# A change to a kernel

A Trainium2 kernel in raw Bass. Each change is traced through the code before it is run; then its result is given, and at the end why.

## The inputs

From the reference program:

~~~python
kernel_name = 'mk_perceiver_d2_seqx_r4_4dc64f'
~~~

The reference program's inputs, by name, type and shape:

~~~text
x: float32 [16, 64, 256]
ctx_1024: float32 [16, 1601, 256]
L0_xattn_Wq: float32 [256, 256]
L0_xattn_bq: float32 [256]
L0_xattn_Wk: float32 [256, 256]
L0_xattn_bk: float32 [256]
L0_xattn_Wv: float32 [256, 256]
L0_xattn_bv: float32 [256]
L0_attn_in_proj_w: float32 [1024, 256]
L0_attn_in_proj_b: float32 [1024]
L0_attn_conv_w: float32 [512, 1, 4]
L0_attn_conv_b: float32 [512]
L0_attn_x_proj_w: float32 [48, 512]
L0_attn_dt_proj_w: float32 [512, 16]
L0_attn_dt_proj_b: float32 [512]
L0_attn_A_log: float32 [512, 16]
L0_attn_D_param: float32 [512]
L0_attn_out_proj_w: float32 [256, 512]
L0_attn_out_proj_b: float32 [256]
L0_ffn_W_fc: float32 [1024, 256]
L0_ffn_W_proj: float32 [256, 1024]
L1_xattn_Wq: float32 [256, 256]
L1_xattn_bq: float32 [256]
L1_xattn_Wk: float32 [256, 256]
L1_xattn_bk: float32 [256]
L1_xattn_Wv: float32 [256, 256]
L1_xattn_bv: float32 [256]
L1_xattn_Wo: float32 [256, 256]
L1_xattn_bo: float32 [256]
L1_attn_Wq: float32 [256, 256]
L1_attn_bq: float32 [256]
L1_attn_Wk: float32 [256, 256]
L1_attn_bk: float32 [256]
L1_attn_Wv: float32 [256, 256]
L1_attn_bv: float32 [256]
L1_attn_Wo: float32 [256, 256]
L1_attn_bo: float32 [256]
L1_attn_Wtq: float32 [2, 256]
L1_attn_btq: float32 [2]
L1_attn_Wfq: float32 [256, 2]
L1_attn_bfq: float32 [256]
L1_ffn_gate_w: float32 [256, 8]
L1_ffn_gate_b: float32 [8]
L1_ffn_w1: float32 [8, 256, 256]
L1_ffn_b1: float32 [8, 256]
L1_ffn_w2: float32 [8, 256, 256]
L1_ffn_b2: float32 [8, 256]
~~~

## The kernel

This version passes the check below. Parts that the changes do not touch are left out, as marked.

~~~python
from contextlib import ExitStack
import numpy as np
import concourse.bass as bass
# ... lines 4 to 9 stand in the diff
AX = mybir.AxisListType
P = 128
B, L, D = 16, 64, 256
LK = 1601
TOK = B * L
TILES = TOK // P
KD = D // P
HALF = 512
EPS = 1e-5
NEG = -3.0e38
ROWS = LK // P
# ... lines 21 to 24 left out
CH = DI // P
FF = 1024
FM = FF // P
H, DH = 16, 16
HG = P // DH
DV = DH + 1
# ... lines 31 to 42 left out
def tools(nc, ctx):
    def sb(name, shape, dt=F32):
        return ctx.enter_context(nc.sbuf_tensor(name, shape, dt))
    def ps(name, shape=(P, HALF), dt=F32):
        return ctx.enter_context(nc.psum_tensor(name, list(shape), dt))
    def sem(name):
        return ctx.enter_context(nc.semaphore(name))
    return sb, ps, sem
def col(k, name, i=0):
    a, _ = COLS[name]
    return k.cols[:, a + i:a + i + 1]
def rowvec(k, name):
    return k.rows[:, ROWV[name], :]
def layer_norm(nc, k, tag, loads=None):
    with ExitStack() as ctx:
        sb, ps, sem = tools(nc, ctx)
        mv = sb(f"{tag}_mv", [P, TILES, 2])
        veps = sb(f"{tag}_veps", [P, TILES])
        sd = sb(f"{tag}_sd", [P, TILES])
        rstd = sb(f"{tag}_rstd", [P, TILES])
        tp = [ps(f"{tag}_tp{i}") for i in range(4)]
        s_dve = sem(f"{tag}_dve")
        s_sd = sem(f"{tag}_sd_ready")
        s_xn = sem(f"{tag}_xn")
        s_tp = sem(f"{tag}_tp_done")
        s_ev = sem(f"{tag}_ev")
        block = ctx.enter_context(nc.Block())
# ... lines 70 to 72 left out
        def _(e):
# ... lines 74 to 85 left out
            e.tensor_scalar(veps[:, :], mv[:, :, 1], EPS, None, ALU.add).then_inc(s_dve, 1)
            e.wait_ge(s_sd, 1)
            e.reciprocal(rstd[:, :], sd[:, :]).then_inc(s_dve, 1)
            e.wait_ge(s_dve, base + 3)
            for t in range(TILES):
                e.tensor_scalar(k.xn[:, t, :], k.x[:, t, :], mv[:, t, 0:1], rstd[:, t:t + 1],
                                ALU.subtract, ALU.mult).then_inc(s_xn, 1)
        @block.scalar
        def _(e):
            e.wait_ge(s_dve, 3 if tag == "ln0" else 2)
            e.activation(sd[:, :], veps[:, :], ACT.Sqrt).then_inc(s_sd, 1)
            for t in range(TILES):
                e.wait_ge(s_tp, t + 1)
                e.activation(k.xT[:, :, t * P:(t + 1) * P],
                             tp[t % 4][:, 0:D].rearrange("p (c n) -> p c n", c=KD), ACT.Copy
                             ).then_inc(s_ev, 1)
        @block.tensor
        def _(e):
            if tag == "ln0":
                e.wait_ge(k.s_const, k.n_ident)
            for t in range(TILES):
                e.wait_ge(s_xn, t + 1)
# ... lines 108 to 112 left out
                i.then_inc(s_tp, 1)
def tile_stats(e, k, t):
    pick = (lambda a: a[:, t, :]) if isinstance(t, int) else (lambda a: a[:, bass.ds(t, 1), :].squeeze(1))
    return e.bn_stats(pick(k.stats), pick(k.x))
# ... lines 117 to 125 left out
def cross_attention(nc, k, loads):
    scale = 1.0 / float(D) ** 0.5
    with ExitStack() as ctx:
        sb, ps, sem = tools(nc, ctx)
        qT = k.xn[:, :, :].rearrange("p t d -> p (t d)").rearrange("p (c n) -> p c n", c=KD)
# ... lines 131 to 134 left out
        pT = sb("pT", [P, ROWS + 1, P])
        mx = sb("mx", [P, 1])
# ... lines 137 to 140 left out
        on = sb("on", [P, D])
        onT = sb("onT", [P, KD, P])
        S = ps("S", [P, 4 * HALF])
        tps = [ps(f"ptp{i}") for i in range(2)]
        O = ps("O")
        X = ps("X")
# ... lines 147 to 150 left out
        s_sc = sem("a_sc")
        s_m1 = sem("a_m1")
        s_mx = sem("a_mx")
        s_ex = sem("a_ex")
        s_tp = sem("a_tp")
        s_te = sem("a_te")
        s_pv = sem("a_pv")
        s_ri = sem("a_ri")
        s_on = sem("a_on")
        s_ot = sem("a_ot")
        s_oe = sem("a_oe")
        s_wv = sem("a_wv")
        s_xa = sem("a_xa")
        block = ctx.enter_context(nc.Block())
# ... lines 165 to 171 left out
        def _(e):
            load_rest(e, k)
            load_columns(e, k, 1, 1)
            load_rows(e, k, 1, 1)
            loads(e)
            for i in range(2, TILES):
                e.wait_ge(s_sc, i - 1)
                load_columns(e, k, i, i % 2)
                e.wait_ge(s_pv, i - 1)
                load_rows(e, k, i, i % 2)
# ... lines 182 to 201 left out
            def turn(i, g):
                if 4 * i + g >= 2:
                    e.wait_ge(s_te, 4 * i + g - 1)
                for c in groups[g]:
                    j = e.transpose(tps[g % 2][0:n_keys(c), (c % 4) * P:(c % 4 + 1) * P], prob[i % 2][:, keys(c)],
                                    k.ident[:, :])
                j.then_inc(s_tp, 1)
# ... lines 209 to 237 left out
            def project_out(i):
                e.wait_ge(s_oe, i + 1)
                for c in range(KD):
                    j = e.matmul(X[:, D:2 * D], onT[:, c, :], k.wv0[:, c, :], start=c == 0, stop=c == 1)
                j.then_inc(s_wv, 1)
# ... lines 243 to 353 left out
        sb, ps, sem = tools(nc, ctx)
# ... lines 355 to 370 left out
        s_xe = sem("m_xe")
# ... lines 372 to 377 left out
        s_st = sem("m_st")
        s_a = sem("m_a")
        block = ctx.enter_context(nc.Block())
# ... lines 381 to 384 left out
            def project(n):
                if n >= 4:
                    e.wait_ge(s_xp, min(n - 3, 8))
                    if n - 3 > 8:
                        e.wait_ge(s_rs, n - 3 - 8)
                c, h = xblocks[n % 8]
                for kt in range(KD):
                    i = e.matmul(zp[n % 4][:, :], k.w_in[:, kt, (n // 8 * CH + c) * P:(n // 8 * CH + c + 1) * P],
                                 k.xT[:, kt, h * HALF:(h + 1) * HALF], start=kt == 0, stop=kt == 1)
                i.then_inc(s_in, 1)
# ... lines 395 to 512 left out
        def _(e):
            for n, (c, h) in enumerate(xblocks[:5]):
                hs = slice(h * HALF, (h + 1) * HALF)
                e.wait_ge(s_dl, n + 1)
                e.tensor_tensor(m.du[:, c, hs], m.delta[:, c, hs], m.u[:, c, hs], ALU.mult)
        @block.sync
        def _(e):
            e.wait_ge(s_xe, 2)
            for w in range(2):
                e.dma_start(m.bc_dram[:, :, w, :].rearrange("h n t -> n h t"),
                            bc[32 + DS * w:32 + DS * (w + 1), :].rearrange("n (h t) -> n h t", h=2)).then_inc(s_st, 16)
            e.wait_ge(s_st, 32)
            for g in range(SLOTS):
                load_states(e, m, g)
# ... lines 527 to 537 left out
    rows = m.bc_dram[h, n:n + 2, :, :].rearrange("n w t -> (n w t)")
    e.dma_start(m.bcs[g % SLOTS][:, :, :, :].rearrange("p n w t -> p (n w t)"),
                rows.unsqueeze(0).to_broadcast([P, 4 * HALF])).then_inc(m.s_bc[g % SLOTS], 16)
def mamba_scan(nc, k, m):
    with ExitStack() as ctx:
        sb, ps, sem = tools(nc, ctx)
# ... lines 544 to 546 left out
        S = [k.xn[:, 4:8, :].rearrange("p t d -> p (t d)")] + [k.w_in[:, i, :] for i in range(2)]
# ... lines 548 to 552 left out
        s_z = sem("n_z")
# ... lines 554 to 564 left out
        s_xa = sem("n_xa")
        block = ctx.enter_context(nc.Block())
# ... lines 567 to 578 left out
        def _(e):
            for g in range(SLOTS, STEPS // 2):
                last = 2 * (g - SLOTS) + 2
                e.wait_ge(s_bu, last)
                e.wait_ge(s_hc, last - pooled_before(last))
                if pooled_before(last):
                    e.wait_ge(s_hp, pooled_before(last))
                load_states(e, m, g)
# ... lines 587 to 609 left out
            def weigh(s):
                e.wait_ge(s_h, s + 1)
                if pooled_before(s):
                    e.wait_ge(s_yp, pooled_before(s))
                e.tensor_tensor(hp[:, :, :], S[s % NS].rearrange("p (c n) -> p c n", c=2),
                                shared(slot(s)[:, s % 2, 1, :]), ALU.mult).then_inc(s_hp, 1)
# ... lines 616 to 638 left out
            def weigh(s):
                d = s - pooled_before(s)
                e.wait_ge(s_C, d + 1)
                e.wait_ge(s_h, s + 1)
                if d >= 2:
                    e.wait_ge(s_y, d - 1)
                e.tensor_tensor(hc[d % 2][:, :, :], S[s % NS].rearrange("p (c n) -> p c n", c=2),
                                shared(C[d % 2][:, :]), ALU.mult).then_inc(s_hc, 1)
# ... lines 647 to 668 left out
        def _(e):
# ... lines 670 to 696 left out
            for u, (h, cp) in enumerate(UNITS):
                if u:
                    e.wait_ge(s_yg, u)
                for j in range(2):
                    c = 2 * cp + j
                    e.matmul(Y[:, j, :], m.diagD[:, c, :], m.u[:, c, h * HALF:(h + 1) * HALF], start=True, stop=False,
                             skip_group_check=True)
# ... lines 704 to 721 left out
def spiking_ffn(nc, k):
    beta, thr, steps = 0.9, 1.0, 5
    with ExitStack() as ctx:
        sb, ps, sem = tools(nc, ctx)
        r_sb = [sb(f"r{i}", [P, HALF]) for i in range(2)]
        hT = sb("hT", [P, FM, TOK])
# ... lines 728 to 743 left out
        block = ctx.enter_context(nc.Block())
        blocks = [(m, h) for h in range(2) for m in range(FM)]
        @block.tensor
        def _(e):
# ... lines 748 to 768 left out
            e.wait_ge(k.s_w4, k.n_w4)
# ... lines 770 to 779 left out
        def _(e):
            for h in range(2):
# ... lines 782 to 787 left out
                for g in (2 * h, 2 * h + 1):
# ... lines 789 to 791 left out
                    e.activation(y[g % 2][:, :], yp[g % 2][:, :], ACT.Copy).then_inc(s_y, 1)
            for t in range(TILES):
# ... lines 794 to 796 left out
                e.activation(raw[t % 4][:, :], fp[t % 4][:, :], ACT.Copy).then_inc(s_ke, 1)
        @block.gpsimd
        def _(e):
            for n, (m, h) in enumerate(blocks):
                e.wait_ge(s_re, n + 1)
                r = r_sb[n % 2]
                e.tensor_tensor(hT[:, m, h * HALF:(h + 1) * HALF], r[:, :], r[:, :], ALU.mult).then_inc(s_h, 1)
# ... lines 804 to 811 left out
        def _(e):
# ... lines 813 to 825 left out
            for g in range(TILES // 2):
# ... lines 827 to 829 left out
                for s in range(1, steps):
# ... lines 831 to 833 left out
                    chain(e.scalar_tensor_tensor(nxt, cur, thr, drive[:, :], ALU.is_gt, ALU.subtract,
                                                 reverse1=True))
                    cur = nxt
                count(cur, False)
                x = k.x[:, 2 * g:2 * g + 2, :].rearrange("p t d -> p (t d)")
                e.wait_ge(s_d, n)
# ... lines 840 to 972 stand in the diff
        s_ot = sem("h_ot")
# ... lines 974 to 1108 stand in the diff
SLOTS_W = 4
ON_DVE = 2
HT = TILES // 2
def phase_and_experts(nc, k, out):
    scale = 1.0 / float(D) ** 0.5
    n_pairs = float(L * L)
    with ExitStack() as ctx:
        sb, ps, sem = tools(nc, ctx)
        qT = k.w_in
        kT = sb("k5T", [P, KD, TOK])
# ... lines 1119 to 1122 left out
        pT = sb("p5T", [P, TILES, P])
        cn = sb("cn", [P, TILES, D])
        diag, dd = (cn[:, HT * i:HT * (i + 1), :].rearrange("p t d -> p (t d)").rearrange(
            "p (g t n) -> p g t n", g=2, n=L) for i in range(2))
        dq = pT[:, :, :].rearrange("p t n -> p (t n)").rearrange("p (g t n) -> p g t n", g=2, n=L)
        dist = k.rows[:, 4:6, :].rearrange("p r d -> p (r d)").rearrange("p (t n) -> p t n", n=L)
        dev = sb("dev", [P, TILES, L])[:, :, :]
        small = sb("small", [P, 8, TILES])
        rowsum, mean, rowsq, var, std, thr, mx, tot = (small[:, i, :] for i in range(8))
        ri = sb("ri5", [P, TILES])
        ok = sb("ok", [P, TILES, L])
        ady = sb("ady", [P, TILES, L])
        sm = sb("sm5", [P, TILES, L])
        pb = k.w_out[:, :, :].rearrange("p c (t n) -> p (c t) n", n=P)
# ... lines 1137 to 1141 left out
        bias = sb("bias5", [P, D])
        mv = sb("mv5", [P, TILES, 2])
        veps = sb("veps5", [P, TILES])
        sd = sb("sd5", [P, TILES])
        rstd = sb("rstd5", [P, TILES])
# ... lines 1147 to 1154 left out
        BK = [ps(f"BK{i}") for i in range(8)]
# ... lines 1156 to 1159 left out
        s_z = sem("p_z")
# ... lines 1161 to 1163 left out
        s_st = sem("e_st")
        s_ln = sem("e_ln")
        s_sd = sem("e_sd")
        s_xn = sem("e_xn")
        s_tp = sem("e_tp")
# ... lines 1169 to 1180 left out
        block = ctx.enter_context(nc.Block())
# ... lines 1182 to 1194 left out
        for table, steps in ((pe_at, pe_steps), (ac_at, ac_steps), (ve_at, ve_steps)):
# ... lines 1196 to 1220 left out
        def _(e):
# ... lines 1222 to 1232 left out
            def project(n):
                w, m, h = n // 4, n // 2 % 2, n % 2
                ac(("v", 4 + n) if n < 4 else ("qk", n - 4))
                for c in range(KD):
                    i = e.matmul(BK[n % 4][:, :], k.w5[w][:, c, m * P:(m + 1) * P],
                                 k.xT[:, c, h * HALF:(h + 1) * HALF], start=c == 0, stop=c == 1)
                done(i, ("qk", n))
# ... lines 1240 to 1267 left out
            def turn(h):
                ac(("exp", h))
                for u, t in enumerate(tiles_of(h)):
                    i = e.transpose(BK[4 + h][:, u * P:(u + 1) * P], pb[:, t, :], k.ident[:, :])
                done(i, ("pT", h))
# ... lines 1273 to 1451 left out
            def move_normed(h):
                for u, t in enumerate(tiles_of(h)):
                    e.wait_ge(s_tp, t + 1)
                    src = BK[6 + u % 2][:, 0:D].rearrange("p (c n) -> p c n", c=KD)
                    e.activation(k.x_hi[:, :, t * P:(t + 1) * P], src, ACT.Copy)
                    e.activation(k.xT[:, :, t * P:(t + 1) * P], src, ACT.Copy).then_inc(s_xh, 1)
            def root(h):
                e.wait_ge(s_ln, 3 * h + 2)
                e.activation(sd[:, HT * h:HT * (h + 1)], veps[:, HT * h:HT * (h + 1)], ACT.Sqrt).then_inc(s_sd, 1)
# ... lines 1461 to 1498 left out
        def _(e):
            e.memset(pb[:, :, :], 0.0).then_inc(s_z, 1)
            for j in range(ON_DVE, 2 * E):
                e.wait_ge(s_hi, j + 1)
                e.tensor_tensor(k.w_lo[j // 2][:, j % 2, :, :], k.raw[j % SLOTS_W][:, :, :],
                                k.w_hi[j // 2][:, j % 2, :, :].bitcast(F32), ALU.subtract).then_inc(s_lp, 1)
        @block.vector
        def _(e):
# ... lines 1507 to 1566 left out
            chain(e.tensor_scalar(ok[:, :, :], ok[:, :, :], -NEG, NEG, ALU.mult, ALU.add), "add")
# ... lines 1568 to 1575 left out
            def denominators(h):
                ac(("exp", h))
                ts = slice(HT * h, HT * (h + 1))
                for b in range(2):
                    rows = slice(64 * b, 64 * b + 64)
# ... lines 1581 to 1598 left out
            def normalise(h):
                hs = slice(HT * h, HT * (h + 1))
# ... lines 1601 to 1606 left out
                e.wait_ge(s_sd, h + 1)
                e.reciprocal(rstd[:, hs], sd[:, hs]).then_inc(s_ln, 1)
                e.wait_ge(s_ln, 3 * h + 3)
                for t in tiles_of(h):
                    e.tensor_scalar(k.xn[:, t, :], k.x[:, t, :], mv[:, t, 0:1], rstd[:, t:t + 1],
                                    ALU.subtract, ALU.mult).then_inc(s_xn, 1)
# ... lines 1613 to 1618 left out
            def choose(h):
                hs = slice(HT * h, HT * (h + 1))
# ... lines 1621 to 1642 left out
                e.tensor_tensor(comb[:, hs, :], pick[0][:, hs, :], pick[1][:, hs, :], ALU.add).then_inc(s_t, 1)
# ... lines 1644 to 1669 left out
            done(e.tensor_copy(pT[:, 0:HT, :], BK[4][:, :].rearrange("p (t n) -> p t n", n=P)), ("pT", 0))
# ... lines 1671 to 1698 left out
def perceiver(nc, t, out):
    with ExitStack() as ctx:
        sb, ps, sem = tools(nc, ctx)
        k = Names()
        k.ctx, k.ctxT = t["ctx"], t["ctxT"]
        k.x = sb("x", [P, TILES, D])
        k.xn = sb("xn", [P, TILES, D])
        k.xT = sb("xT", [P, KD, TOK])
        k.ident = sb("ident", [P, P])
        k.cols = sb("cols", [P, NCOLS])
        k.rows = sb("rows", [P, NROWS, D])
        k.bc_dram = nc.dram_tensor("bc_rows", (2, DS, 2, HALF), F32, kind="Internal").ap()
# ... lines 1711 to 1717 stand in the diff
        k.stats = sb("stats", [P, TILES, 6])
        k.wfq = sb("wfq", [2, D])
        k.btq = sb("btq", [P, 2])
        k.wg = sb("wg", [P, KD, E])
# ... lines 1722 to 1726 left out
        k.s_w3, k.s_w4 = sem("s_w3"), sem("s_w4")
        k.n_w3 = 32
        k.n_w4 = 16 * (5 + KD)
# ... lines 1730 to 1732 left out
        k.s_x, k.s_rows, k.s_const, k.s_w0 = (sem(n) for n in ("s_x", "s_rows", "s_const", "s_w0"))
        k.n_ident = k.n_const = 8 + 3 + 3 + E
# ... lines 1735 to 1740 left out
        sb1, _, _ = tools(nc, ctx1)
# ... lines 1742 to 1752 left out
        def early_loads(e):
# ... lines 1754 to 1761 left out
            e.dma_start(k.trig[:, :, :], t["trig"]).then_inc(k.s_w4, 16)
            e.dma_start(k.wfq[:, :], t["wfq"]).then_inc(k.s_w5, 16)
            e.dma_start(k.btq[:, :], t["btq"].unsqueeze(0).to_broadcast([P, 2])).then_inc(k.s_w5, 16)
            e.dma_start(k.wg[:, :, :], t["wg"].rearrange("(c p) n -> p c n", p=P)).then_inc(k.s_w6, 16)
            e.dma_start(k.gateb[:, :], t["gateb"].unsqueeze(0).to_broadcast([P, E])).then_inc(k.s_w6, 16)
            e.dma_start(k.b2[:, :], t["b2"]).then_inc(k.s_w6, 16)
        with nc.Block() as block:
            @block.sync
            def _(e):
                e.dma_start(k.x[:, :, :], t["x"].rearrange("b l d -> (b l) d").rearrange("(t p) d -> p t d", p=P)
                            ).then_inc(k.s_x, 16)
                load_columns(e, k, 0, 0)
                load_rows(e, k, 0, 0)
            @block.scalar
            def _(e):
                e.dma_start(k.cols[:, :], t["cols"]).then_inc(k.s_w0, 16)
                for n, w in (("wq0", k.wq0), ("wk0T", k.wk0T), ("wv0", k.wv0)):
                    e.dma_start(w[:, :, :], t[n].rearrange("(c p) n -> p c n", p=P)).then_inc(k.s_w0, 16)
                load_vectors(e, 0, 1, k.s_bv)
# ... lines 1781 to 1787 stand in the diff
                def chain(ins):
                    nonlocal n
                    n += 1
                    ins.then_inc(k.s_const, 1)
                    e.wait_ge(k.s_const, n)
# ... lines 1793 to 1796 left out
                chain(e.memset(k.ident[:, :], 0.0))
                keep(k.ident[:, :], ALU.not_equal, 1.0, 0, [[-1, P]], 1)
                chain(e.memset(k.causal[:, :], 1.0))
                for b in range(2):
                    keep(k.causal[64 * b:64 * b + 64, :], ALU.is_ge, 0.0, 0, [[-1, L]], 1)
                chain(e.memset(k.own_head[:, :], 1.0))
                keep(k.own_head[:, :], ALU.is_ge, 0.0, 0, [[-DH, HG]], 1)
                keep(k.own_head[:, :], ALU.is_ge, 0.0, DH - 1, [[DH, HG]], -1)
# ... lines 1805 to 1819 left out
        k.w4 = [sb3(f"w4{i}", [P, KD, D]) for i in range(4)]
# ... lines 1821 to 1823 left out
        def late_weights(block):
            @block.sync
            def _(e):
                e.dma_start(k.w_fc[:, :, :], t["w_fc"].rearrange("(c p) n -> p c n", p=P)).then_inc(k.s_w3, 16)
                e.dma_start(k.w_pr[:, :, :], t["w_pr"].rearrange("(c p) n -> p c n", p=P)).then_inc(k.s_w3, 16)
                for i in range(4):
                    e.dma_start(k.w4[i][:, :, :], t[f"w4{i}"].rearrange("(c p) n -> p c n", p=P)).then_inc(k.s_w4, 16)
# ... lines 1831 to 1833 left out
                for c in range(KD):
                    e.dma_start(k.c0T[:, c, :].rearrange("p (b n) -> p b n", n=L),
                                t["ctxT"][:, c * P:(c + 1) * P, 0:L].rearrange("b p n -> p b n")).then_inc(k.s_w4, 16)
# ... lines 1837 to 1849 left out
        layer_norm(nc, k, "ln2")
        with ExitStack() as wctx:
            sb, _, _ = tools(nc, wctx)
            k.qkb = sb("qkb", [P, TILES, 2 * H, DH])
            k.vx = sb("vx", [P, TILES, H, DV])
            k.vs = sb("vs", [P, TILES, H, DV])
            k.s_vs = sem("s_vs")
            def swap_batches(block):
                @block.sync
                def _(e):
                    for b in range(2):
                        e.dma_start(k.vs[64 * b:64 * b + 64, :, :, :], k.vx[64 * (1 - b):64 * (1 - b) + 64, :, :, :]
                                    ).then_inc(k.s_vs, 16)
            spiking_ffn(nc, k)
# ... lines 1864 to 1870 stand in the diff
            k.raw = [sb(f"raw_w{r}", [P, KD, D]) for r in range(SLOTS_W)]
            k.w_hi = [sb(f"w_hi{x}", [P, 2, KD, D], F32R) for x in range(E)]
            k.w_lo = [sb(f"w_lo{x}", [P, 2, KD, D], F32R) for x in range(E)]
            k.x_hi, k.x_lo = (sb(n, [P, KD, TOK], F32R) for n in ("x_hi", "x_lo"))
            k.s_w = [sem(f"e_w{i}") for i in range(SLOTS_W)]
            phase_and_experts(nc, k, out)
def rotary():
    half = DH // 2
# ... lines 1879 to 1883 left out
def layout(inputs):
    a = {n: np.asarray(v) for n, v in inputs.items()}
    T = np.transpose
    cols = [T(a["L0_xattn_bq"].reshape(2, P)), T(a["L0_xattn_bk"].reshape(2, P)),
            T(a["L0_attn_in_proj_b"].reshape(8, P)),
            T(a["L0_attn_conv_w"].reshape(4, P, 4), (1, 0, 2)).reshape(P, 16),
# ... lines 1890 to 1894 left out
    rows = [a[n] for n in ("L0_xattn_bv", "L0_attn_out_proj_b", "L1_xattn_bq", "L1_xattn_bk", "L1_xattn_bv",
# ... lines 1896 to 1922 left out
~~~

## The check

Each version is built for the chip and then run in the instruction-level simulator with its race detector on. The run must end, and the outputs must be finite and agree with the reference within bounds. A version can fail by a data race, a semaphore race, a deadlock, NaN or inf, wrong values, a read of memory that it has not written, or a refusal by the build. The simulator fills memory that was never written with NaN and refuses most reads of bytes that still belong to an earlier tile.

## Change 1, to the kernel above

~~~diff
--- before.py
+++ after.py
@@ -4,6 +4,7 @@
 from concourse import mybir
 F32 = mybir.dt.float32
 F32R = mybir.dt.float32r
+BF16 = mybir.dt.bfloat16
 U32 = mybir.dt.uint32
 ALU = mybir.AluOpType
 ACT = mybir.ActivationFunctionType
@@ -840,133 +841,48 @@
                 chain(e.scalar_tensor_tensor(x, cnt[:, :], 1.0 / steps, x, ALU.mult, ALU.add))
                 for t in (2 * g, 2 * g + 1):
                     tile_stats(e, k, t)
+LEAD = 3
 def windowed_attention(nc, k):
-    with ExitStack() as ctx:
-        sb, _, _ = tools(nc, ctx)
-        qT = sb("q4T", [P, TILES, KD, P])
-        kT = sb("k4T", [P, TILES, KD, P])
-        windowed_projections(nc, k, qT, kT)
-        windowed_heads(nc, k, qT, kT, k.vx)
-def windowed_projections(nc, k, qT, kT):
-    with ExitStack() as ctx:
-        sb, ps, sem = tools(nc, ctx)
-        NR = 4
-        t2 = [sb(f"t2{i}", [P, 2 * H, DH]) for i in range(NR)]
-        t1 = [sb(f"t1{i}", [P, 2 * H, DH]) for i in range(NR)]
-        rot = [sb(f"rot{i}", [P, 2 * H, DH]) for i in range(NR)]
-        Q = [ps(f"Q{i}") for i in range(4)]
-        TQ = [ps(f"TQ{i}") for i in range(2)]
-        s_pj = sem("w_pj")
-        s_b = sem("w_b")
-        s_sn = sem("w_sn")
-        s_cs = sem("w_cs")
-        s_rt = sem("w_rt")
-        s_tq = sem("w_tq")
-        s_qe = sem("w_qe")
-        with nc.Block() as block:
-            @block.tensor
-            def _(e):
-                e.wait_ge(k.s_w4, k.n_w4)
-                def turn(t):
-                    e.wait_ge(s_rt, t + 1)
-                    if t >= 2:
-                        e.wait_ge(s_qe, t - 1)
-                    for c in range(2 * KD):
-                        i = e.transpose(TQ[t % 2][:, c * P:(c + 1) * P],
-                                        rot[t % NR][:, c * HG:(c + 1) * HG, :].rearrange("p h d -> p (h d)"),
-                                        k.ident[:, :])
-                    i.then_inc(s_tq, 1)
-                def project(t):
-                    if t >= 4:
-                        e.wait_ge(s_b, t - 3)
-                    for c in range(KD):
-                        i = e.matmul(Q[t % 4][:, 0:D], k.xT[:, c, t * P:(t + 1) * P], k.w4[0][:, c, :],
-                                     start=c == 0, stop=c == 1)
-                    i.then_inc(s_pj, 1)
-                for t in range(4):
-                    project(t)
-                for t in range(TILES):
-                    if t + 4 < TILES:
-                        project(t + 4)
-                    turn(t)
-            @block.scalar
-            def _(e):
-                for t in range(TILES):
-                    e.wait_ge(s_tq, t + 1)
-                    src = TQ[t % 2][:, :].rearrange("p (c n) -> p c n", n=P)
-                    e.activation(qT[:, t, :, :], src[:, 0:KD, :], ACT.Copy)
-                    e.activation(kT[:, t, :, :], src[:, KD:2 * KD, :], ACT.Copy).then_inc(s_qe, 1)
-            @block.gpsimd
-            def _(e):
-                e.wait_ge(k.s_w4, k.n_w4)
-                for t in range(TILES):
-                    e.wait_ge(s_b, t + 1)
-                    if t >= NR:
-                        e.wait_ge(s_rt, t - NR + 1)
-                    hd = DH // 2
-                    sn = [k.trig[:, 1, i * hd:(i + 1) * hd].unsqueeze(1).to_broadcast([P, 2 * H, hd]) for i in range(2)]
-                    e.tensor_tensor(t2[t % NR][:, :, 0:hd], k.qkb[:, t, :, hd:DH], sn[0], ALU.mult)
-                    e.tensor_tensor(t2[t % NR][:, :, hd:DH], k.qkb[:, t, :, 0:hd], sn[1], ALU.mult).then_inc(s_sn, 1)
-            @block.vector
-            def _(e):
-                e.wait_ge(k.s_w4, k.n_w4)
-                bias = rowvec(k, "bq4").rearrange("p (h d) -> p h d", d=DH)
-                def queries(t):
-                    e.wait_ge(s_pj, t + 1)
-                    e.tensor_tensor(k.qkb[:, t, 0:H, :], Q[t % 4][:, 0:D].rearrange("p (h d) -> p h d", d=DH), bias,
-                                    ALU.add).then_inc(s_b, 1)
-                def cosines(t):
-                    e.wait_ge(s_b, t + 1)
-                    if t >= NR:
-                        e.wait_ge(s_rt, t - NR + 1)
-                    cs = k.trig[:, 0, :].unsqueeze(1).to_broadcast([P, 2 * H, DH])
-                    e.tensor_tensor(t1[t % NR][:, :, :], k.qkb[:, t, :, :], cs, ALU.mult).then_inc(s_cs, 1)
-                def rotate(t):
-                    e.wait_ge(s_cs, t + 1)
-                    e.wait_ge(s_sn, t + 1)
-                    if t >= NR:
-                        e.wait_ge(s_tq, t - NR + 1)
-                    e.tensor_tensor(rot[t % NR][:, :, :], t1[t % NR][:, :, :], t2[t % NR][:, :, :], ALU.add
-                                    ).then_inc(s_rt, 1)
-                queries(0)
-                queries(1)
-                cosines(0)
-                for t in range(TILES):
-                    if t + 2 < TILES:
-                        queries(t + 2)
-                    if t + 1 < TILES:
-                        cosines(t + 1)
-                    rotate(t)
-                e.tensor_tensor(k.x[:, :, :], k.x[:, :, :],
-                                rowvec(k, "bo4").unsqueeze(1).to_broadcast([P, TILES, D]), ALU.add)
-def windowed_heads(nc, k, qT, kT, vx):
     scale = float(DH) ** -0.5
     with ExitStack() as ctx:
         sb, ps, sem = tools(nc, ctx)
-        qs = [sb(f"hqs{i}", [P, KD, P]) for i in range(2)]
+        t1 = [sb(f"t1{i}", [P, 2 * H, DH]) for i in range(2)]
+        t2 = [sb(f"t2{i}", [P, 2 * H, DH]) for i in range(2)]
+        rot = [sb(f"rot{i}", [P, 2 * H, DH]) for i in range(2)]
+        qT = [sb(f"q4T{i}", [P, KD, P]) for i in range(4)]
+        kT = [sb(f"k4T{i}", [P, KD, P]) for i in range(2)]
         kb = [sb(f"hkb{i}", [P, 2, KD, HG * L]) for i in range(2)]
         mx = [sb(f"hmx{i}", [P, H]) for i in range(2)]
         sm = [sb(f"hsm{i}", [P, H, L]) for i in range(2)]
-        pb = [sb(f"hpb{i}", [P, H, L]) for i in range(2)]
         pT = sb("hpT", [P, H // 2, P])
         v2 = [sb(f"hv2{i}", [P, H // 2, 2, 2, DV]) for i in range(2)]
         ri = sb("hri", [P, H])
-        on = [sb(f"hon{i}", [P, D]) for i in range(2)]
+        on = sb("hon", [P, D])
         onT = sb("honT", [P, KD, P])
-        S = ps("hS", [P, 2 * HALF])
-        TP = [ps(f"hTP{i}") for i in range(2)]
+        mv = sb("hmv", [P, TILES, 2])
+        veps = sb("hveps", [P, TILES])
+        sd = sb("hsd", [P, TILES])
+        rstd = sb("hrstd", [P, TILES])
+        S = [ps(f"hS{i}", [P, 2 * HALF]) for i in range(2)]
+        T = [ps(f"hT{i}") for i in range(2)]
         O = ps("hO")
         X = ps("hX")
         s_z = sem("h_z")
-        s_v2 = sem("h_v2")
-        s_qs = sem("h_qs")
+        s_pj = sem("h_pj")
+        s_b = sem("h_b")
+        s_cs = sem("h_cs")
+        s_sn = sem("h_sn")
+        s_rt = sem("h_rt")
+        s_tq = sem("h_tq")
+        s_qe = sem("h_qe")
+        s_kb = sem("h_kb")
         s_sc = sem("h_sc")
-        s_mk = sem("h_mk")
         s_mx = sem("h_mx")
         s_sm = sem("h_sm")
         s_ex = sem("h_ex")
         s_tp = sem("h_tp")
         s_te = sem("h_te")
+        s_v2 = sem("h_v2")
         s_pv = sem("h_pv")
         s_ri = sem("h_ri")
         s_on = sem("h_on")
@@ -974,135 +890,292 @@
         s_oe = sem("h_oe")
         s_wo = sem("h_wo")
         s_xa = sem("h_xa")
+        s_bo = sem("h_bo")
+        s_st = sem("h_st")
+        s_ln = sem("h_ln")
+        s_sd = sem("h_sd")
+        s_xn = sem("h_xn")
+        s_tx = sem("h_tx")
+        s_xe = sem("h_xe")
         block = ctx.enter_context(nc.Block())
-        def pipeline(e, sub):
-            for i in range(4):
-                sub(i, i % 2, i - 2, i - 3, lambda t: t >= 0)
-            with e.Fori(2, TILES // 2) as j:
-                for r in range(2):
-                    sub(j * 2 + r, r, j * 2 + (r - 2), j * 2 + (r - 3), lambda t: True)
-            for i in range(TILES, TILES + 3):
-                sub(i, i % 2, i - 2, i - 3, lambda t: t < TILES)
-        def at(a, i):
-            return a[:, i] if isinstance(i, int) else a[:, bass.ds(i, 1)].squeeze(1)
+        tile = lambda t: 0 <= t < TILES
+        steps = range(-LEAD, TILES + 2)
         @block.tensor
         def _(e):
-            def sub(i, r, a, c, has):
-                if has(i):
-                    e.wait_ge(s_qs, i + 1)
-                    e.wait_ge(s_mk, i)
-                    for g in range(KD):
+            e.wait_ge(k.s_w4, k.n_w4)
+            e.wait_ge(k.s_const, k.n_const)
+            def project(t):
+                if t >= 1:
+                    e.wait_ge(s_b, t)
+                if t >= LEAD + 3:
+                    e.wait_ge(s_xa, t - LEAD - 2)
+                for c in range(KD):
+                    j = e.matmul(X[:, D:2 * D], k.xT[:, c, t * P:(t + 1) * P], k.w4[0][:, c, :], start=c == 0, stop=c == 1)
+                j.then_inc(s_pj, 1)
+            def turn_rotated(t):
+                e.wait_ge(s_rt, t + 1)
+                if t >= 1:
+                    e.wait_ge(s_qe, t)
+                if t - 4 >= 0:
+                    e.wait_ge(s_oe, t - 3)
+                for c in range(2 * KD):
+                    j = e.transpose(T[1][:, c * P:(c + 1) * P], rot[t % 2][:, c * HG:(c + 1) * HG, :].rearrange("p h d -> p (h d)"),
+                                    k.ident[:, :])
+                j.then_inc(s_tq, 1)
+            def scores(t):
+                e.wait_ge(s_kb, t + 1)
+                if t >= 2:
+                    e.wait_ge(s_sm, t - 1)
+                for g in range(KD):
+                    for b in range(2):
+                        e.matmul(S[t % 2][64 * b:64 * b + 64, g * HALF:(g + 1) * HALF], qT[t % 4][:, g, 64 * b:64 * b + 64],
+                                 kb[t % 2][:, b, g, :], start=True, stop=False, skip_group_check=True)
+                for g in range(KD):
+                    j = e.matmul(S[t % 2][:, g * HALF:(g + 1) * HALF], k.ident16[:, :],
+                                 k.masked16[:, :].unsqueeze(1).to_broadcast([P, HG, L]), start=False, stop=True,
+                                 skip_group_check=True)
+                j.then_inc(s_sc, 1)
+            def turn(t, g):
+                e.wait_ge(s_ex, t + 1)
+                if 2 * t + g:
+                    e.wait_ge(s_te, 2 * t + g)
+                for u in range(4):
+                    h = 2 * (4 * g + u)
+                    j = e.transpose(T[0][:, u * P:(u + 1) * P], sm[t % 2][:, h:h + 2, :].rearrange("p h n -> p (h n)"),
+                                    k.ident[:, :])
+                j.then_inc(s_tp, 1)
+            def weigh(t):
+                e.wait_ge(s_v2, t + 1)
+                if t:
+                    e.wait_ge(s_on, t)
+                for g in range(2):
+                    e.wait_ge(s_te, 2 * t + g + 1)
+                    for h in range(4 * g, 4 * g + 4):
                         for b in range(2):
-                            j = e.matmul(S[64 * b:64 * b + 64, g * HALF:(g + 1) * HALF],
-                                         qs[r][:, g, 64 * b:64 * b + 64], kb[r][:, b, g, :],
-                                         start=True, stop=True)
-                    j.then_inc(s_sc, 1)
-                if has(a):
-                    e.wait_ge(s_ex, a + 1)
-                    for g in range(2):
-                        for u in range(4):
-                            h = 2 * (4 * g + u)
-                            j = e.transpose(TP[g][:, u * P:(u + 1) * P],
-                                            pb[r][:, h:h + 2, :].rearrange("p h n -> p (h n)"), k.ident[:, :])
-                        j.then_inc(s_tp, 1)
-                if has(c):
-                    e.wait_ge(s_on, c + 1)
-                    e.wait_ge(s_xa, c)
-                    for g in range(KD):
-                        j = e.transpose(X[:, g * P:(g + 1) * P], on[1 - r][:, g * P:(g + 1) * P], k.ident[:, :])
-                    j.then_inc(s_ot, 1)
-                if has(a):
-                    e.wait_ge(s_on, a)
-                    e.wait_ge(s_v2, a + 1)
-                    for g in range(2):
-                        e.wait_ge(s_te, a * 2 + (g + 1))
-                        for h in range(4 * g, 4 * g + 4):
-                            for b in range(2):
-                                j = e.matmul(O[64 * b:64 * b + 64, 2 * h * DV:2 * (h + 1) * DV],
-                                             pT[:, h, 64 * b:64 * b + 64],
-                                             v2[r][:, h, b, :, :].rearrange("p u d -> p (u d)"), start=True, stop=True)
-                    j.then_inc(s_pv, 1)
-                if has(c):
-                    e.wait_ge(s_oe, c + 1)
-                    for g in range(KD):
-                        j = e.matmul(X[:, D:2 * D], onT[:, g, :], k.w4[3][:, g, :], start=g == 0, stop=g == 1)
-                    j.then_inc(s_wo, 1)
-            pipeline(e, sub)
+                            j = e.matmul(O[64 * b:64 * b + 64, 2 * h * DV:2 * (h + 1) * DV], pT[:, h, 64 * b:64 * b + 64],
+                                         v2[t % 2][:, h, b, :, :].rearrange("p u d -> p (u d)"), start=True, stop=True)
+                j.then_inc(s_pv, 1)
+            def turn_out(t):
+                e.wait_ge(s_on, t + 1)
+                e.wait_ge(s_qe, min(t + 4, TILES))
+                if t >= 1:
+                    e.wait_ge(s_oe, t)
+                if t >= 5:
+                    e.wait_ge(s_xe, min(t - 4, 2))
+                for g in range(KD):
+                    j = e.transpose(T[1][:, g * P:(g + 1) * P], on[:, g * P:(g + 1) * P], k.ident[:, :])
+                j.then_inc(s_ot, 1)
+            def project_out(t):
+                e.wait_ge(s_oe, t + 1)
+                e.wait_ge(s_b, min(t + LEAD + 3, TILES))
+                if t >= 1:
+                    e.wait_ge(s_xa, t)
+                for g in range(KD):
+                    j = e.matmul(X[:, 0:D], onT[:, g, :], k.w4[3][:, g, :], start=g == 0, stop=g == 1)
+                j.then_inc(s_wo, 1)
+            def turn_normed(n):
+                e.wait_ge(s_xn, 2 * n + 2)
+                if n < 3:
+                    e.wait_ge(s_oe, min(5 + n, TILES))
+                if n >= 1:
+                    e.wait_ge(s_xe, n)
+                for t in (2 * n, 2 * n + 1):
+                    for c in range(KD):
+                        j = e.transpose(T[1][:, (2 * (t % 2) + c) * P:(2 * (t % 2) + c + 1) * P],
+                                        k.xn[:, t, c * P:(c + 1) * P], k.ident[:, :])
+                j.then_inc(s_tx, 1)
+            for i in steps:
+                if tile(i):
+                    scores(i)
+                if tile(i - 1):
+                    turn(i - 1, 0)
+                if tile(i + LEAD):
+                    project(i + LEAD)
+                if tile(i - 2):
+                    turn_out(i - 2)
+                if tile(i - 1):
+                    turn(i - 1, 1)
+                if tile(i + 2):
+                    turn_rotated(i + 2)
+                if tile(i - 1):
+                    weigh(i - 1)
+                if tile(i - 2):
+                    project_out(i - 2)
+                if i in (6, 7):
+                    turn_normed(i - 6)
+            turn_normed(2)
+            turn_normed(3)
         @block.scalar
         def _(e):
-            def sub(i, r, a, c, has):
-                if has(a):
-                    e.wait_ge(s_pv, a)
-                    for g in range(2):
-                        e.wait_ge(s_tp, a * 2 + (g + 1))
-                        e.activation(pT[:, 4 * g:4 * g + 4, :], TP[g][:, :].rearrange("p (u n) -> p u n", n=P),
-                                     ACT.Copy).then_inc(s_te, 1)
-                if has(c):
-                    e.wait_ge(s_ot, c + 1)
-                    e.wait_ge(s_wo, c)
-                    e.activation(onT[:, :, :], X[:, 0:D].rearrange("p (c n) -> p c n", c=KD), ACT.Copy
-                                 ).then_inc(s_oe, 1)
-                if has(i):
-                    if not isinstance(i, int) or i >= 2:
-                        e.wait_ge(s_tp, (i - 1) * 2)
-                    e.wait_ge(s_sm, i + 1)
-                    e.activation(pb[r][:, :, :], sm[r][:, :, :], ACT.Exp, scale=scale).then_inc(s_ex, 1)
-            pipeline(e, sub)
+            e.wait_ge(s_z, 2)
+            e.wait_ge(k.s_vs, 32)
+            def spread_values(t):
+                if t >= 2:
+                    e.wait_ge(s_pv, t - 1)
+                for u in range(2):
+                    rows = slice(64 * u, 64 * u + 64)
+                    for b in range(2):
+                        src = (k.vx if b == u else k.vs)[rows, t, :, :].rearrange("p (h w) d -> p h w d", w=2)
+                        j = e.activation(v2[t % 2][rows, :, b, u, :], src[:, :, u, :], ACT.Copy)
+                j.then_inc(s_v2, 1)
+            def move_turned(t, g):
+                if g == 0 and t:
+                    e.wait_ge(s_pv, t)
+                e.wait_ge(s_tp, 2 * t + g + 1)
+                e.activation(pT[:, 4 * g:4 * g + 4, :], T[0][:, :].rearrange("p (u n) -> p u n", n=P), ACT.Copy
+                             ).then_inc(s_te, 1)
+            def move_out(t):
+                e.wait_ge(s_ot, t + 1)
+                if t:
+                    e.wait_ge(s_wo, t)
+                e.activation(onT[:, :, :], T[1][:, 0:D].rearrange("p (c n) -> p c n", c=KD), ACT.Copy).then_inc(s_oe, 1)
+            def move_rotated(t):
+                e.wait_ge(s_tq, t + 1)
+                src = T[1][:, :].rearrange("p (c n) -> p c n", n=P)
+                if t >= 4:
+                    e.wait_ge(s_sc, t - 3)
+                e.activation(qT[t % 4][:, :, :], src[:, 0:KD, :], ACT.Copy)
+                if t >= 2:
+                    e.wait_ge(s_kb, t - 1)
+                e.activation(kT[t % 2][:, :, :], src[:, KD:2 * KD, :], ACT.Copy).then_inc(s_qe, 1)
+            def exponentials(t):
+                e.wait_ge(s_sm, t + 1)
+                e.activation(sm[t % 2][:, :, :], sm[t % 2][:, :, :], ACT.Exp, scale=scale).then_inc(s_ex, 1)
+            def root(h):
+                hs = slice(HT * h, HT * (h + 1))
+                e.wait_ge(s_ln, 3 * h + 2)
+                e.activation(sd[:, hs], veps[:, hs], ACT.Sqrt).then_inc(s_sd, 1)
+            def move_normed(n):
+                e.wait_ge(s_tx, n + 1)
+                e.activation(k.xT[:, :, 2 * n * P:(2 * n + 2) * P].rearrange("p c (u n) -> p c u n", u=2),
+                             T[1][:, :].rearrange("p (u c n) -> p c u n", u=2, c=KD), ACT.Copy).then_inc(s_xe, 1)
+            for i in steps:
+                if tile(i - 1):
+                    move_turned(i - 1, 0)
+                if tile(i - 2):
+                    move_out(i - 2)
+                if tile(i - 1):
+                    move_turned(i - 1, 1)
+                if tile(i + 2):
+                    move_rotated(i + 2)
+                if tile(i):
+                    spread_values(i)
+                if tile(i):
+                    exponentials(i)
+                if i == 5:
+                    root(0)
+                if i in (6, 7):
+                    move_normed(i - 6)
+            root(1)
+            move_normed(2)
+            move_normed(3)
         @block.gpsimd
         def _(e):
             for r in range(2):
                 e.memset(v2[r][:, :, :, :, :], 0.0).then_inc(s_z, 1)
-            def sub(i, r, a, c, has):
-                if has(i):
-                    if not isinstance(i, int) or i >= 2:
-                        e.wait_ge(s_sc, i - 1)
-                    e.tensor_copy(qs[r][:, :, :], at(qT, i))
-                    keys = at(kT, i)
+            hd = DH // 2
+            sn = [k.trig[:, 1, i * hd:(i + 1) * hd].unsqueeze(1).to_broadcast([P, 2 * H, hd]) for i in range(2)]
+            e.wait_ge(k.s_w4, k.n_w4)
+            def sines(t):
+                e.wait_ge(s_b, t + 1)
+                if t >= 2:
+                    e.wait_ge(s_rt, t - 1)
+                e.tensor_tensor(t2[t % 2][:, :, 0:hd], k.qkb[:, t, :, hd:DH], sn[0], ALU.mult)
+                e.tensor_tensor(t2[t % 2][:, :, hd:DH], k.qkb[:, t, :, 0:hd], sn[1], ALU.mult).then_inc(s_sn, 1)
+            def spread_keys(t):
+                e.wait_ge(s_qe, t + 1)
+                if t >= 2:
+                    e.wait_ge(s_sc, t - 1)
+                for c in range(KD):
                     for b in range(2):
-                        for c in range(KD):
-                            j = e.tensor_tensor(kb[r][:, b, c, :].rearrange("p (h n) -> p h n", n=L),
-                                                keys[:, c, b * L:(b + 1) * L].unsqueeze(1).to_broadcast([P, HG, L]),
-                                                k.own_head[:, :].unsqueeze(2).to_broadcast([P, HG, L]), ALU.mult)
-                    j.then_inc(s_qs, 1)
-            pipeline(e, sub)
+                        j = e.tensor_tensor(kb[t % 2][:, b, c, :].rearrange("p (h n) -> p h n", n=L),
+                                            kT[t % 2][:, c, b * L:(b + 1) * L].unsqueeze(1).to_broadcast([P, HG, L]),
+                                            k.own_head[:, :].unsqueeze(2).to_broadcast([P, HG, L]), ALU.mult)
+                j.then_inc(s_kb, 1)
+            for i in steps:
+                if tile(i + 1):
+                    spread_keys(i + 1)
+                if tile(i + LEAD):
+                    sines(i + LEAD)
         @block.vector
         def _(e):
-            e.wait_ge(s_z, 2)
-            e.wait_ge(k.s_vs, 32)
-            def sub(i, r, a, c, has):
-                if has(i):
-                    if not isinstance(i, int) or i >= 2:
-                        e.wait_ge(s_pv, i - 1)
-                    for u in range(2):
-                        rows = slice(64 * u, 64 * u + 64)
-                        for b in range(2):
-                            src = at(vx if b == u else k.vs, i)[rows, :, :].rearrange("p (h w) d -> p h w d", w=2)
-                            j = e.tensor_copy(v2[r][rows, :, b, u, :], src[:, :, u, :])
-                    j.then_inc(s_v2, 1)
-                    e.wait_ge(s_sc, i + 1)
-                    if not isinstance(i, int) or i >= 2:
-                        e.wait_ge(s_ex, i - 1)
-                    e.tensor_tensor(sm[r][:, :, :], S[:, :].rearrange("p (h n) -> p h n", n=L),
-                                    k.masked[:, :].unsqueeze(1).to_broadcast([P, H, L]), ALU.add).then_inc(s_mk, 1)
-                    e.wait_ge(s_mk, i + 1)
-                    e.reduce_max(mx[r][:, :], sm[r][:, :, :], AX.X).then_inc(s_mx, 1)
-                    e.wait_ge(s_mx, i + 1)
-                    e.tensor_tensor(sm[r][:, :, :], sm[r][:, :, :], mx[r][:, :].unsqueeze(2).to_broadcast([P, H, L]),
-                                    ALU.subtract).then_inc(s_sm, 1)
-                if has(a):
-                    e.wait_ge(s_pv, a + 1)
-                    Ov = O[:, 0:H * DV].rearrange("p (h d) -> p h d", d=DV)
-                    e.reciprocal(ri[:, :], Ov[:, :, DH]).then_inc(s_ri, 1)
-                    e.wait_ge(s_ri, a + 1)
-                    e.tensor_tensor(on[r][:, :].rearrange("p (h d) -> p h d", d=DH), Ov[:, :, 0:DH],
-                                    ri[:, :].unsqueeze(2).to_broadcast([P, H, DH]), ALU.mult).then_inc(s_on, 1)
-                if has(c):
-                    e.wait_ge(s_wo, c + 1)
-                    x = at(k.x, c)
-                    e.tensor_tensor(x, x, X[:, D:2 * D], ALU.add).then_inc(s_xa, 1)
-                    e.wait_ge(s_xa, c + 1)
-                    tile_stats(e, k, c)
-            pipeline(e, sub)
+            bias = rowvec(k, "bq4").rearrange("p (h d) -> p h d", d=DH)
+            cs = k.trig[:, 0, :].unsqueeze(1).to_broadcast([P, 2 * H, DH])
+            e.wait_ge(k.s_w4, k.n_w4)
+            def queries(t):
+                e.wait_ge(s_pj, t + 1)
+                e.tensor_tensor(k.qkb[:, t, 0:H, :], X[:, D:2 * D].rearrange("p (h d) -> p h d", d=DH), bias, ALU.add
+                                ).then_inc(s_b, 1)
+            def cosines(t):
+                e.wait_ge(s_b, t + 1)
+                if t >= 2:
+                    e.wait_ge(s_rt, t - 1)
+                e.tensor_tensor(t1[t % 2][:, :, :], k.qkb[:, t, :, :], cs, ALU.mult).then_inc(s_cs, 1)
+            def rotate(t):
+                e.wait_ge(s_cs, t + 1)
+                e.wait_ge(s_sn, t + 1)
+                if t >= 2:
+                    e.wait_ge(s_tq, t - 1)
+                e.tensor_tensor(rot[t % 2][:, :, :], t1[t % 2][:, :, :], t2[t % 2][:, :, :], ALU.add).then_inc(s_rt, 1)
+            def shift(t):
+                e.wait_ge(s_sc, t + 1)
+                Sv = S[t % 2][:, :].rearrange("p (h n) -> p h n", n=L)
+                if t >= 2:
+                    e.wait_ge(s_sm, t - 1)
+                e.reduce_max(mx[t % 2][:, :], Sv, AX.X).then_inc(s_mx, 1)
+                e.wait_ge(s_mx, t + 1)
+                if t >= 2:
+                    e.wait_ge(s_tp, 2 * (t - 1))
+                e.tensor_tensor(sm[t % 2][:, :, :], Sv, mx[t % 2][:, :].unsqueeze(2).to_broadcast([P, H, L]), ALU.subtract
+                                ).then_inc(s_sm, 1)
+            def divide(t):
+                e.wait_ge(s_pv, t + 1)
+                Ov = O[:, 0:H * DV].rearrange("p (h d) -> p h d", d=DV)
+                e.reciprocal(ri[:, :], Ov[:, :, DH]).then_inc(s_ri, 1)
+                e.wait_ge(s_ri, t + 1)
+                if t:
+                    e.wait_ge(s_ot, t)
+                e.tensor_tensor(on[:, :].rearrange("p (h d) -> p h d", d=DH), Ov[:, :, 0:DH],
+                                ri[:, :].unsqueeze(2).to_broadcast([P, H, DH]), ALU.mult).then_inc(s_on, 1)
+            def residual(t):
+                e.wait_ge(s_wo, t + 1)
+                e.wait_ge(s_bo, 1)
+                x = k.x[:, t, :]
+                e.tensor_tensor(x, x, X[:, 0:D], ALU.add).then_inc(s_xa, 1)
+                e.wait_ge(s_xa, t + 1)
+                tile_stats(e, k, t).then_inc(s_st, 1)
+            def normalise(h):
+                hs = slice(HT * h, HT * (h + 1))
+                e.wait_ge(s_st, HT * (h + 1))
+                for t in range(HT * h, HT * (h + 1)):
+                    j = e.bn_aggr(mv[:, t, :], k.stats[:, t, :])
+                j.then_inc(s_ln, 1)
+                e.wait_ge(s_ln, 3 * h + 1)
+                e.tensor_scalar(veps[:, hs], mv[:, hs, 1], EPS, None, ALU.add).then_inc(s_ln, 1)
+                e.wait_ge(s_sd, h + 1)
+                e.reciprocal(rstd[:, hs], sd[:, hs]).then_inc(s_ln, 1)
+                e.wait_ge(s_ln, 3 * h + 3)
+                for t in range(HT * h, HT * (h + 1)):
+                    e.tensor_scalar(k.xn[:, t, :], k.x[:, t, :], mv[:, t, 0:1], rstd[:, t:t + 1],
+                                    ALU.subtract, ALU.mult).then_inc(s_xn, 1)
+            for i in steps:
+                if tile(i + 2):
+                    rotate(i + 2)
+                if i == -1:
+                    e.tensor_tensor(k.x[:, :, :], k.x[:, :, :],
+                                    rowvec(k, "bo4").unsqueeze(1).to_broadcast([P, TILES, D]), ALU.add).then_inc(s_bo, 1)
+                if tile(i):
+                    shift(i)
+                if tile(i + LEAD):
+                    queries(i + LEAD)
+                    cosines(i + LEAD)
+                if tile(i - 2):
+                    residual(i - 2)
+                if tile(i - 1):
+                    divide(i - 1)
+                if i == 5:
+                    normalise(0)
+            normalise(1)
 def load_matrix(e, k, j):
     e.dma_start(k.raw[j % SLOTS_W][:, :, :], k.w_experts[j % 2][j // 2].rearrange("(c p) n -> p c n", p=P)
                 ).then_inc(k.s_w[j % SLOTS_W], 16)
@@ -1711,7 +1784,8 @@
         k.trig = sb("trig", [P, 2, DH])
         k.own_head = sb("own_head", [P, HG])
         k.causal = sb("causal", [P, L])
-        k.masked = sb("masked", [P, L])
+        k.masked16 = sb("masked16", [P, L], BF16)
+        k.ident16 = sb("ident16", [P, P], BF16)
         k.same_batch = sb("same_batch", [P, P])
         k.diag64 = sb("diag64", [P, L])
         k.iota8 = sb("iota8", [P, E])
@@ -1781,7 +1855,8 @@
             @block.vector
             def _(e):
                 e.wait_ge(k.s_const, k.n_const)
-                e.tensor_scalar(k.masked[:, :], k.causal[:, :], -NEG, NEG, ALU.mult, ALU.add)
+                e.tensor_scalar(k.masked16[:, :], k.causal[:, :], -NEG, NEG, ALU.mult, ALU.add)
+                e.tensor_copy(k.ident16[:, :], k.ident[:, :])
             @block.gpsimd
             def _(e):
                 n = 0
@@ -1864,7 +1939,6 @@
             layer_norm(nc, k, "ln3", swap_batches)
             windowed_attention(nc, k)
         ctx3.close()
-        layer_norm(nc, k, "ln4")
         with ExitStack() as ectx:
             sb, _, _ = tools(nc, ectx)
             k.w_experts = (t["w1"], t["w2"])
~~~

### Trace

**Step 1. The hunks in order.**
- Header: adds `BF16`.
- `windowed_projections` and `windowed_heads` (with `Fori`) merge into one unrolled block. PSUM is `S` 2×2 banks, `T` 2, `O` 1, `X` 1. Steps run i = -3..9.
- Tensor: `project`, `turn_rotated`, `scores` with a bf16 mask matmul, `turn`, `weigh`, `turn_out`, `project_out`, `turn_normed`.
- Scalar: takes over `spread_values`, and has all evacuations of `T`, `root` and `move_normed`.
- GpSimd: zeroes `v2`, then `sines` and `spread_keys`.
- Vector: `queries`, `cosines`, `rotate`, `shift`, `divide`, `residual`, `normalise`.
- Setup: `masked` becomes `masked16`, and `ident16` is new.
- Driver: the call `layer_norm(nc, k, "ln4")` is gone.

**Step 2. Space.** PSUM is 4+2+1+1 = 8 banks, exactly the eight that exist. In SBUF, the two whole-sequence transposes (8 KiB each per partition) shrink to 4+2 tiles of 1 KiB, and two 4 KiB `pb` buffers go, so pressure within the block falls.

**Step 3. Do the two halves of bank `X` collide?** At PE step i, `project(i+3)` writes columns 256..511 and `project_out(i-2)` writes 0..255.
- For t = i-2, `e.wait_ge(s_b, min(t + LEAD + 3, TILES))` asks for i+4 capped at 8, so `queries(i+3)` has finished reading.
- In the other direction, `project(6)` at i=3 waits `s_xa` ≥ 1, and the only earlier `project_out` is tile 0. `project(7)` waits 2.
- Each group's two matmuls are adjacent on the PE, so neither group's start flag cuts into the other.

**Step 4. Bank `T[1]`, three writers.**
- `turn_rotated(7)` at i=5 waits `s_oe` ≥ 4; the last `turn_out` before it is tile 3.
- `turn_out(0)` at i=2 waits `s_qe` ≥ 4; `turn_rotated(3)` ran at i=1.
- `turn_normed(0)` at i=6 waits `s_oe` ≥ 5; the last was tile 4.
- `turn_out(5)` at i=7 waits `s_xe` ≥ 1, and tiles 6 and 7 wait 2.
- Suspicion: `turn_normed(2)` waits `s_oe` ≥ 7, though `turn_out(7)` needs 8. `project_out(7)`, ahead of it on the same queue, already waits `s_oe` ≥ 8, which closes this.

**Step 5. `scores` and the mask.** The first matmuls start both 64-row halves of each bank, so quadrants 0-1 and 2-3 get their bits set on all 512 columns. The identity matmul with `start=False` then adds 8×64 = 512 mask columns. It uses bf16 on both sides, and -3.0e38 fits bf16's range. A causal 1 gives 3e38 - 3e38 = 0. The zeros of `ident16` times a finite mask stay zero, so no NaN arises. `masked16` and `ident16` are written in the setup block, several blocks earlier. `S[t%2]` is reused after `s_sm` ≥ t-1, which is the subtraction of tile t-2.

**Step 6. Ring buffers.**
- `sm[t%2]`: `shift(t)` waits `s_tp` ≥ 2(t-1), both transposes of t-2.
- `qT[t%4]`: waits `s_sc` ≥ t-3, tile t-4.
- `kT[t%2]`: waits `s_kb` ≥ t-1; `kb` waits `s_sc` ≥ t-1.
- `rot` waits `s_tq`; `t1` and `t2` wait `s_rt`.
- `pT` waits `s_pv` ≥ t before its first half is rewritten; `on` waits `s_ot`, `onT` waits `s_wo`.
- `v2` is zeroed before Scalar passes `s_z` ≥ 2, and `k.vs` is covered by `s_vs` ≥ 32.

**Step 7. Does the schedule deadlock?**
- Start: `project(0)`, `queries(0)`, `cosines(0)` and `sines(0)` at i=-3. At i=-2, `rotate(0)`, `turn_rotated(0)`, `move_rotated(0)`. At i=-1, `spread_keys(0)`. At i=0, `scores(0)`.
- Middle, i=5: `project_out(3)` needs `s_b` = 8, given by `queries(7)` at i=4. `residual(3)` then makes `s_st` = 4, `normalise(0)` raises `s_ln` to 2, and Scalar's `root(0)` at i=5 answers. `turn_normed(0)` at i=6 gets `s_xn`.
- End: `residual(7)` at i=9 gives `s_st` = 8, and `root(1)` answers `normalise(1)`. Everything progresses.

**Step 8. Normalisation counts.** `s_ln` gains three per half: aggregate, `veps`, `rstd`. The waits 3h+1, 3h+2 and 3h+3 match. The Trainium skill warns that a same-engine read after write needs a semaphore on VectorE, and these waits supply it. `tile_stats` follows `s_xa`, and `bo4` is added to `k.x` before any residual.

**Step 9. What replaces ln4's `xT`?** `turn_normed` writes tile t, channel chunk c at block `2 * (t % 2) + c` of `T[1]`. For n=0:
- block 0 = tile 0, chunk 0
- block 1 = tile 0, chunk 1
- block 2 = tile 1, chunk 0
- block 3 = tile 1, chunk 1

`move_normed` reads `"p (u c n) -> p u c n"`, so its dims are [128, u=2, c=2, 128]. Its output is `k.xT[...]` viewed as `"p c (u n) -> p c u n"`, dims [128, c=2, u=2, 128]. The shapes are numerically equal, so a shape check has nothing to refuse. An activation pairs elements by position, with no axis names:
- out (0,0) = xT chunk 0, tile 0 ← block 0, right.
- out (0,1) = xT chunk 0, tile 1 ← in (0,1) = block 1 = tile 0, chunk 1, wrong.
- out (1,0) = xT chunk 1, tile 0 ← in (1,0) = block 2 = tile 1, chunk 0, wrong.
- out (1,1) is right.

Could the source view be permuted elsewhere? The string is `"p (u c n) -> p u c n"`, with no swap to `p c u n`, and the output is not swapped either. The fault stands for all four n.

**Step 10. Does anyone read those bytes?** In `phase_and_experts`, `project(n)` multiplies `k.w5` by `k.xT[:, c, h * HALF:(h + 1) * HALF]` for the attention projections. The later rewrite of `k.xT` by that phase's own `move_normed` comes after its attention. So every token's projection mixes half of another tile's channels. The values are finite but unrelated to the right ones, and they feed the phase attention and the experts after it.

**Step 11. Weighing.** The waits of the new pipeline close, and the bank reuse closes. The transposed pairing in `move_normed` is certain on every schedule, and no race or hang was found ahead of it. The forecast is finite outputs that disagree with the reference. The remaining doubt is a builder rule on the mask matmul's operand shapes, or a loose bound.

Verdict before the run: it gives wrong values (chance of passing: 4 in 100).

### Result

The version passed the check. It also gave the right result on a Trainium2 chip.

## Why change 1 passed

A near version deadlocked:

~~~text
DeadlockException: Deadlock detected!
simulate(): machine quiescent with 9 timeline(s) still parked — deadlock:
  Core 0: PE waits for ACT, ACT waits for PE.
  Core 0: PE is stuck at I-4078 (Matmult, kernel.py:966): h_xe (Sem223) is 2 and must be >= 3. ACT I-4261 (Activation, kernel.py:1050) would add 1, but comes 4 instructions after I-4256, where ACT is stuck; 1 more instruction would add to it.
  Core 0: ACT is stuck at I-4256 (EventSemaphore, just before kernel.py:1031): h_ot (Sem213) is 7 and must be >= 8. PE I-4079 (Matmult, kernel.py:966) would add 1, but comes 1 instruction after I-4078, where PE is stuck.
[cut]
~~~

From that version to this one:

~~~diff
--- before.py
+++ after.py
@@ -962,5 +962,5 @@
                     e.wait_ge(s_oe, t)
                 if t >= 5:
-                    e.wait_ge(s_xe, (t - 4))
+                    e.wait_ge(s_xe, min(t - 4, 2))
                 for g in range(KD):
                     j = e.transpose(T[1][:, g * P:(g + 1) * P], on[:, g * P:(g + 1) * P], k.ident[:, :])
~~~

`T[1]` carries rotated tiles, attention outputs and normed tiles, so `turn_out(t)` must not overwrite a normed pair before ScalarE has moved it out. The line is `e.wait_ge(s_xe, min(t - 4, 2))`. In the loop PE runs `turn_normed(0)` at i=6 and `turn_normed(1)` at i=7, each at the step's end. `turn_out(5)` at i=7 therefore needs `s_xe` 1, `turn_out(6)` at i=8 needs 2, and `turn_out(7)` at i=9 still needs only 2, because `turn_normed(2)` comes after the loop.

The near version asks `turn_out(7)` for `t - 4` = 3. The third increment is `move_normed(2)`, which ScalarE issues after its loop. Before that, `move_out(7)` waits for `s_ot` 8, which only `turn_out(7)` gives. The message shows this ring: PE at I-4078 with `h_xe` 2 of 3, ACT at I-4256 with `h_ot` 7 of 8.

The rule comes from the code and the message: a wait must not count an increment that lies, in its engine's program order, behind something the waiter itself releases only after that wait. The cap keeps every needed guard and drops the unreachable one. The chip result is given for this version; none is shown for the near version.

The trace in hindsight. Step 9 went wrong, and steps 10 and 11 rest on it. It held that the views `k.xT[:, :, 2 * n * P:(2 * n + 2) * P]` and `T[1][:, :]` in `move_normed` list tile and chunk in opposite orders. The right outputs, from the simulator and from the chip, rule that out: step 10's reader of `k.xT` is real, so a swapped chunk would have shown in the values. The two patterns, compared character by character after their arrows, have to agree in axis order; step 9 took the mismatch as read and its recheck repeated the same reading. No second fault stands in the passing version.

Step 4 stated "tiles 6 and 7 wait 2", which is correct, but asked only whether 2 is enough. It never asked why the cap exists or whether 3 could be met. Step 7 jumped from `turn_normed(0)` at i=6 to `residual(7)` without tracing PE's `turn_out(7)` against ScalarE's `move_out(7)` and `move_normed(2)`, the one tail where a deadlock was near.

To carry over. When a software-pipelined loop shares a bank with work that finishes after the loop, check each capped wait at the last trips in both directions: enough for the last overwrite, and reachable in the signalling engine's program order. Before calling a copy's axes swapped, compare both rearrange targets character by character.
